# A change to a kernel

A Trainium2 kernel in raw Bass. Each change is traced through the code before it is run; then its result is given, and at the end why.

## The inputs

From the reference program:

~~~python
kernel_name = 'mk_recurrent_d2_jaxref_r4_14fd29'
~~~

The reference program's inputs, by name, type and shape:

~~~text
L0_attn_x: float32 [2, 2048, 256]
L0_attn_Wq: float32 [256, 256]
L0_attn_bq: float32 [256]
L0_attn_Wk: float32 [256, 256]
L0_attn_bk: float32 [256]
L0_attn_Wv: float32 [256, 256]
L0_attn_bv: float32 [256]
L0_attn_Wo: float32 [256, 256]
L0_attn_bo: float32 [256]
L0_attn_layerscale: float32 [256]
L0_ffn_router_weight: float32 [16, 256]
L0_ffn_e_bias: float32 [16]
L0_ffn_gate_w: float32 [16, 128, 256]
L0_ffn_up_w: float32 [16, 128, 256]
L0_ffn_down_w: float32 [16, 256, 128]
L0_ffn_sh_gate_w: float32 [256, 256]
L0_ffn_sh_up_w: float32 [256, 256]
L0_ffn_sh_down_w: float32 [256, 256]
L1_attn_k: float32 [2048, 256]
L1_attn_v: float32 [2048, 256]
L1_ffn_W1: float32 [1024, 256]
L1_ffn_b1: float32 [1024]
L1_ffn_W2: float32 [256, 1024]
L1_ffn_b2: float32 [256]
~~~

## The kernel

This version passes the check below. Parts that the changes do not touch are left out, as marked.

~~~python
from contextlib import ExitStack
import math
import concourse.bass as bass
from concourse import mybir
P = 128
D = 256
KC = D // P
B, S = 2, 2048
T = B * S
TT = T // P
G4 = 4
NCH = TT // G4
CW = G4 * P
E = 16
TOPK, GROUPS, GTOP = 4, 4, 2
# ... lines 16 to 20 left out
NSLOT = NSLOT_T * P
# ... lines 22 to 26 left out
F16 = mybir.dt.float16
# ... lines 28 to 31 left out
X_S = 64.0
# ... lines 33 to 44 left out
def build(nc, a, out):
    with ExitStack() as ctx:
        def sb(name, shape, dt=F32):
            return ctx.enter_context(nc.sbuf_tensor(name, shape, dt))
        def sem(name):
            return ctx.enter_context(nc.semaphore(name))
# ... lines 51 to 54 left out
        xg_d = dram("xg_d", [NSLOT, D])
# ... lines 56 to 67 left out
        xg_p, yg_p = (v.rearrange("(n m p) d -> n p m d", m=2, p=P) for v in (xg_d, yg_d))
        reg_x = sb("reg_x", [P, 8192])
        reg_qk = sb("reg_qk", [P, 8192])
        reg_v = sb("reg_v", [P, 4096])
        reg_e = sb("reg_e", [P, NE * 512 + NE * D])
        reg_w = sb("reg_w", [P, 3072])
        def f16(r, lo, n):
            return r[:, lo:lo + n].bitcast(F16)
        xT = [f16(reg_x, h * 4096, 4096).rearrange("p (k t) -> p k t", k=KC) for h in range(2)]
        qkT = [f16(reg_qk, h * 4096, 4096).rearrange("p (k t) -> p k t", k=2 * KC) for h in range(2)]
        qsT = [f16(reg_qk, h * 4096, 4096).rearrange("p (k t) -> p k t", k=KC) for h in range(2)]
        vp = [f16(reg_v, h * 2048, 2048).rearrange("p (t e) -> p t e", e=D) for h in range(2)]
        vb = vp
        GU_W, DN_W = NE * 512, NE * D
        gu_all = reg_e[:, 0:GU_W].bitcast(F16).rearrange("p (e h k c) -> p e h k c", h=2, k=KC, c=D)
        dn_all = reg_e[:, GU_W:GU_W + DN_W].bitcast(F16).rearrange("p (e h c) -> p e h c", h=2, c=D)
        gu = [gu_all[:, :, h, :, :] for h in range(2)]
        dn = [dn_all[:, :, h, :] for h in range(2)]
        wqkT = [sb(f"wqkT{h}", [P, KC, 2 * D], F16) for h in range(2)]
        woT = [sb(f"woT{h}", [P, KC, D], F16) for h in range(2)]
        wv = [sb(f"wv{h}", [P, KC, D], F16) for h in range(2)]
        wpT = [sb(f"wpT{h}", [P, KC, D], F16) for h in range(2)]
        kbT = [sb(f"kbT{h}", [P, KC, NB], F16) for h in range(2)]
        gram = [sb(f"gram{h}", [P, KC, D], F16) for h in range(2)]
        w1T = sb("w1T", [P, KC, FF], F16)
        w2T = sb("w2T", [P, FF // P, D], F16)
        rwT = [sb(f"rwT{h}", [P, KC, E], F16) for h in range(2)]
        bvf = sb("bvf", [P, KC])
        bvc = [sb(f"bvc{h}", [P, KC, 33], F16) for h in range(2)]
        bias3 = sb("bias3", [33, 3 * D])
        biasz = sb("biasz", [33, 3 * D], F16)
        ones33 = sb("ones33", [33, P], F16)
        onesf = sb("onesf", [P, P])
        ident = sb("ident", [P, P])
# ... lines 102 to 109 left out
        slot_i = sb("slot_i", [P, TOPK, TT], I32)
        w4 = sb("w4", [P, TOPK, TT])
        expert_of = sb("expert_of", [1, NSLOT_T], I32)
        before_h = sb("before_h", [P, P], F16)
        ones_h = sb("ones_h", [P, P], F16)
        sel_h = sb("sel_h", [P, TT * E], F16)
        tile_no = sb("tile_no", [1, NSLOT_T], I32)
        xr = sb("xr", [P, 4, D])
        xin = sb("xin", [P, 2, G4, D])
        stat = sb("stat", [P, 2, G4, 6])
        mv = sb("mv", [P, 2, G4, 2])
        ve = sb("ve", [P, 2, G4])
        rstd = sb("rstd", [P, 2, G4])
        nmr = sb("nmr", [P, 2, G4])
        nn2 = sb("nn2", [P, 2, G4])
        rn2 = sb("rn2", [P, 2, G4])
        att = reg_w[:, 0:1024].rearrange("p (r c) -> p r c", c=CW)
        ah = f16(reg_w, 1024, 1024).rearrange("p (r c) -> p r c", c=CW)
        al = f16(reg_w, 2048, 1024).rearrange("p (r c) -> p r c", c=CW)
        xn = reg_w[:, 0:2048].rearrange("p (b m d) -> p b m d", b=2, d=D)
        def inner_buffers(reg):
            return ([reg[:, 512 * i:512 * (i + 1)].rearrange("p (r c) -> p r c", c=D) for i in range(3)] +
                    [[f16(reg, 1536 + 256 * h, 256).rearrange("p (r c) -> p r c", c=D) for h in range(2)]])
        ex_buf, sh_buf = inner_buffers(reg_w), inner_buffers(reg_v)
        xgT = [f16(reg_w, 2048 + 512 * h, 512).rearrange("p (r k c) -> p r k c", r=2, k=KC) for h in range(2)]
        xs = xin[:, :, :, :].rearrange("p a (b m) d -> p (a b) m d", m=2)
        sres = reg_v[:, 2048:2560].rearrange("p (r d) -> p r d", d=D)
        yres = reg_qk[:, 0:1024].rearrange("p (r m d) -> p r m d", r=2, d=D)
        YR = 4
        yg = reg_e[:, 9216:9216 + YR * TOPK * D].rearrange("p (r k d) -> p r k d", r=YR, d=D)
        ysh = reg_e[:, 6144:6144 + YR * D].rearrange("p (r d) -> p r d", d=D)
# ... lines 141 to 146 stand in the diff
        junk = reg_e[:, 8192:8192 + G4 * D].rearrange("p (m d) -> p m d", d=D)
        st_vb = reg_e[:, 9216:9216 + 4096].rearrange("p (n d) -> p n d", d=D)
        scores, biased, masked, erank = (reg_w[:, 512 * i:512 * (i + 1)] for i in range(4))
        pair_s = reg_w[:, 2048:2816].rearrange("p (n q) -> p n q", q=6)
# ... lines 151 to 154 left out
        ebeat = reg_qk[:, :].rearrange("p (t x) -> p t x", x=E * E)
        cnt = [reg_qk[:, 512 * i:512 * (i + 1)].rearrange("p (t e) -> p t e", e=E) for i in range(3)]
        picks = [reg_qk[:, 2048 + 2048 * i:4096 + 2048 * i].rearrange("p (k t e) -> p k t e", k=TOPK, e=E)
                 for i in range(2)]
        slot_f = reg_qk[:, 6144:6272]
        small = [reg_qk[:, 6272 + 16 * i:6288 + 16 * i] for i in range(8)]
        upto = reg_qk[0:1, 2048:2048 + NSLOT_T * E].rearrange("p (j e) -> p j e", e=E)
        tile_f = reg_qk[0:1, 6400:6400 + NSLOT_T]
        exp_f = reg_qk[0:1, 6560:6560 + NSLOT_T]
        bank = [ctx.enter_context(nc.psum_tensor(f"bank{i}", [P, 512], F32)) for i in range(8)]
        s_bank, a_bank = bank[:4], bank[4:]
        x_all = reg_qk[:, :].rearrange("p (n m d) -> p n m d", m=G4, d=D)
# ... lines 167 to 177 left out
        kn = [[f16(reg_x, h * 4096 + k * 2048, 1024).rearrange("p (n d) -> p n d", d=D) for k in range(KC)]
              for h in range(2)]
        st_w = [reg_qk[:, 1024:3072], reg_qk[:, 3072:5120]]
        below = reg_qk[:, 5120:7168]
        w_sums = reg_qk[:, 7168:7168 + 2 * P].rearrange("p (q n) -> p q n", n=2)
# ... lines 183 to 186 left out
        def spread(ap, axis, n):
            shape = list(ap.shape)
            shape[axis] = n
            return ap.broadcast_to(shape)
        def one(ap, n):
            return ap[bass.ds(n, 1)].rearrange("o p m d -> p (o m) d")
        COUNTS_AT = 14
        def first_step(c):
            return isinstance(c, int) and c == 0
        def by(eng, n, m, body, head=0, pauses={}):
            for c in range(head):
                body(c, c % m, c // m, True)
            cuts = [head] + [c for c in pauses if c < n - m] + [n - m]
            for lo, hi in zip(cuts, cuts[1:]):
                if lo in pauses:
                    pauses[lo]()
                if hi > lo:
                    with eng.Fori(lo // m, hi // m) as g:
                        for i in range(m):
                            body(m * g + i, i, g, True)
            if n - m in pauses:
                pauses[n - m]()
            for i in range(m):
                body(n - m + i, i, n // m - 1, False)
        CR = 4
        def at(k):
            return k + 1 + CR
# ... lines 214 to 277 left out
        def w_bank(n):
            return a_bank[n % 3]
# ... lines 280 to 284 left out
        rex_ld = [sem(f"rex_ld{i}") for i in range(4)]
        q4_st = [sem(f"q4_st{i}") for i in range(2)]
        x_ld = [sem(f"x_ld{i}") for i in range(2)] + rex_ld + bk_ld
        X0 = 16
        xn_st = [sem(f"xn_st{i}") for i in range(2)] + q4_st
# ... lines 290 to 296 stand in the diff
        shared = (shx, sh_buf, bank[2:4])
        routed = (rex, ex_buf, bank[6:])
        shx_st = [sem(f"shx_st{i}") for i in range(2)]
        rex_st = [sem(f"rex_st{i}") for i in range(2)]
        zero_st = sem("zero_st")
# ... lines 302 to 305 left out
        xg_flat = xg_d.rearrange("(p r) d -> p (r d)", p=P)
        xr_ld = [sem(f"xr_ld{i}") for i in range(4)]
        xr_st = [sem(f"xr_st{i}") for i in range(4)]
        sh_ld, SH0 = xr_ld, 16 * (TT // 4)
        y_ld = [sem(f"y_ld{i}") for i in range(YR)]
# ... lines 311 to 313 left out
        q4 = {n: sem("q4_" + n) for n in ("m2", "x1", "mv", "ve", "rs", "nmr", "xn", "t1", "h1", "l1",
# ... lines 315 to 319 left out
        mx_first, mx_act, mx_hi, mx_lo, mx_second, mx_read, mx_evac = (
            sem("mx_" + n) for n in ("first", "act", "hi", "lo", "second", "read", "evac"))
        mx_st = [[sem(f"mx_st{n}{i}") for i in range(2)] for n in ("a", "f")]
        class Mix:
            def __init__(self, nch, nt, stat, mov, pass1, second, pass2, func, scale, bias, split):
# ... lines 325 to 331 left out
                self.first_done = mx_first
                self.act_done = mx_act
                self.hi_done = mx_hi
                self.lo_done = mx_lo
                self.second_done = mx_second
# ... lines 337 to 339 left out
                self.s0 = sum(m.nch // 2 for m in mixes if m.stored is self.stored)
# ... lines 341 to 354 left out
        at_mix = [Mix(S // CW, S // P,
                      lambda part, k, j: qkT[part][:, KC + k, j * P:(j + 1) * P],
                      lambda part, k, c: qkT[part][:, k, bass.ds(c * CW, CW)],
                      THREE, lambda part, j: vp[part][:, j, :], THREE,
                      ACT.Sigmoid, 1.0 / (X_S * X_S * math.sqrt(D)), lambda j: nlogs[:, 0:1], ATT_S)
                  for b in range(B)]
        ff_mix = Mix(NCH, FF // P,
                     lambda part, k, j: w1T[:, k, j * P:(j + 1) * P],
                     lambda part, k, c: xT[part][:, k, bass.ds(c * CW, CW)],
                     ((0, 0), (0, 1)), lambda part, j: w2T[:, j, :], ((0, 0), (1, 0)),
                     ACT.Gelu, 1.0 / X_S, lambda j: b1c[:, j:j + 1], GE_S)
        bk_mix = Mix(NCH, NB // P,
                     lambda part, k, j: kbT[part][:, k, j * P:(j + 1) * P],
                     lambda part, k, c: qsT[part][:, k, bass.ds(c * CW, CW)],
                     THREE, lambda part, j: vb[part][:, j, :], THREE,
                     ACT.Gelu, 1.0 / (QS_S * K_S), None, GE_S)
        bk_tanh, bk_silu = sem("bk_tanh"), sem("bk_silu")
# ... lines 372 to 378 stand in the diff
        end_mo = [(rex["ev"], at(NSLOT_T // 2 - 1))] + [(q, 16 * (NSLOT_T // 4) + 16) for q in rex_st]
        end_late = [(w_hi, BIAS_SLOT + len(late_jobs)), (w_lo, W_SLOTS + LATE_LO), (kn_step, 3 * KC)]
        end_q4 = [(q4["l2"], at(2 * NCH - 1))]
        VB_N = NB // P // NCH
# ... lines 383 to 385 left out
        def _(sp):
# ... lines 387 to 415 left out
            def store_shared(c, i, g, more):
                sp.wait_ge(shx["ev"], at(c))
                sp.dma_start(sh_t[bass.ds(c, 1)].rearrange("o p d -> p (o d)"), sres[:, i, :]
                             ).then_inc(shx_st[i], 16)
                if isinstance(c, int) and c < ZERO_DMAS:
                    zero_slots(c)
            sp.wait_ge(zero_src, 1)
# ... lines 423 to 433 stand in the diff
            def next_slots(c, r):
                sp.wait_ge(rex["xt"], at(c - 4))
                load_slots(c, r)
            for c in range(4):
                if c % 2 == 0:
                    sp.wait_ge(at_mix[0].stored[c // 2], at_mix[0].st(S // CW // 2))
# ... lines 440 to 451 left out
            by(sp, NSLOT_T // 2, 8, slots)
            gate(sp, end_mo)
            def load_shared(c, i):
                sp.dma_start(ysh[:, i, :], sh_t[bass.ds(c, 1)].rearrange("o p d -> p (o d)")
# ... lines 456 to 461 stand in the diff
            def load_x(n, i):
                sp.dma_start(xin[:, i, :, :], one(x_c, n)).then_inc(q4_ld[i], 16)
            def first_parts():
                for i in range(2):
# ... lines 466 to 468 left out
            def first_x(i):
                sp.wait_ge(at_mix[1].stored[i], at_mix[1].st(S // CW // 2))
                load_x(i, i)
            def combined(c, i, g, more):
                if isinstance(c, int) and c == TT - 2:
                    first_x(0)
                sp.wait_ge(cb_done, at(c))
                sp.dma_start(moe_t[bass.ds(c, 1)].rearrange("o p d -> p (o d)"), cres[:, i % 2, :]
                             ).then_inc(cb_st[i % 2], 16)
                if more:
                    load_shared(c + YR, i)
            by(sp, TT, YR, combined, pauses={TT - 8: first_parts})
            first_x(1)
            sp.dma_start(st_vb, rows(a["L1_attn_v"])).then_inc(ld["vb"], 16)
            for i in range(2):
                sp.wait_ge(cb_st[i], 16 * (TT // 2) + 16)
# ... lines 485 to 498 left out
            by(sp, NCH, 2, x1_out)
            for i in range(2):
                sp.wait_ge(q4_st[i], XN0 + 16 * (NCH // 2))
            by(sp, NCH, 2, store_mix(ff_mix, f_c, 0, lambda i: fbuf[i]))
# ... lines 503 to 513 left out
            by(sp, NCH, 2, out_rows)
            gate(sp, end_mix(bk_mix))
        @block.gpsimd
        def _(pool):
            pool.memset(ident[:, :], 0.0).then_inc(ident_zero, 1)
            pool.wait_ge(ident_zero, 1)
            pool.affine_select(out=ident[:, :], in_=ident[:, :], compare_op=ALU.not_equal, fill=1.0, base=0,
# ... lines 521 to 528 left out
            pool.wait_ge(ready_id, 5)
            pool.memset(zeros, 0.0).then_inc(zero_src, 1)
            open_(pool, ln["rs"], q4["m2"], q4["rs"], q4["rn"], pj["rs"])
            def ln_rows(c, i, g, more):
                pool.wait_ge(ln["ve"], at(c))
# ... lines 534 to 545 stand in the diff
                                        ).then_inc(y_ld[c % YR], 16)
            def gather(c):
                if c >= YR:
                    pool.wait_ge(cb_step, TOPK * (c - YR + 1) + CR)
                for k in range(TOPK):
# ... lines 551 to 581 left out
            for b in range(B):
                first_t = b * (S // P)
                if b == 1:
                    second_round()
                    gate(pool, end_mo)
                    gather(0)
                    gather(1)
                def qk_rows(c, i, g, more):
                    pool.wait_ge(pj["ve"], at(first_t + c))
# ... lines 591 to 604 stand in the diff
            def second_block(c, i, g, more):
                pool.wait_ge(q4["ve"], at(c))
                pool.wait_ge(q4["xn"], at(c - 2))
                pool.tensor_tensor(rstd[:, i, :], ve[:, i, :], mhalf[:, :], ALU.pow).then_inc(q4["rs"], 1)
            def query_norms(c, i, g, more):
# ... lines 610 to 625 left out
            by(pool, NCH, 2, both, head=2)
            query_norms(NCH - 1, 1, None, None)
        @block.tensor
        def _(pe):
# ... lines 630 to 636 stand in the diff
                if s == RW:
                    pe.wait_ge(ld["rw"], 16)
                    for k in range(KC):
                        mm = pe.transpose(w_bank(s)[:, k * E:(k + 1) * E], st_rw[:, k * P:(k + 1) * P], ident[0:E, 0:E])
                elif s < WP_SLOT:
                    need, blocks = jobs[s - 1][0:2]
                    pe.wait_ge(ld[need[0]], 16 * {"qk": 2, "o_v": 2, "sh": 3}[need[0]])
                    for n, b in enumerate(blocks):
                        mm = pe.transpose(w_bank(s)[:, n * P:(n + 1) * P], b, ident[:, :])
                elif s == WP_SLOT:
# ... lines 647 to 658 left out
            def turn(c, i, b, src, banks, done, free, ready):
                pe.wait_ge(ready[0], ready[1])
                pe.wait_ge(free[0], free[1])
                for m in range(2):
                    for k in range(KC):
                        mm = pe.transpose(banks[b][:, k * D + m * P:k * D + (m + 1) * P],
                                          src[:, 2 * b + m, k * P:(k + 1) * P], ident[:, :])
                mm.then_inc(done, 1)
            def route(c):
                pe.wait_ge(ln["lo"], at(2 * c + 1))
                pe.wait_ge(w_lo, RW + 1)
                for m in range(G4):
                    for n, (k, (x, y)) in enumerate([(k, p) for k in range(KC) for p in THREE]):
                        mm = pe.matmul(a_bank[3][:, bass.ds((c * G4 + m) * E, E)],
                                       xT[x][:, k, bass.ds(c * CW + m * P, P)], rwT[y][:, k, :],
                                       start=(n == 0), stop=(n == 5))
                mm.then_inc(rt_mm, 1)
            for c in range(NCH):
                for b in range(2):
                    turn(c, c % 2, b, xn4[c % 4], s_bank[2 * (c % 2):2 * (c % 2) + 2], ln["mm"],
# ... lines 679 to 684 left out
            def counts():
                pe.wait_ge(rt_sel, 1)
                pe.matmul(a_bank[2][:, :], before_h[:, :], sel_h[:, :], start=True, stop=True)
                pe.matmul(a_bank[3][:, :], ones_h[:, :], sel_h[:, :], start=True, stop=True).then_inc(rt_cnt, 1)
            def turn_inner(expert, c, i):
# ... lines 690 to 692 left out
                for e in range(2):
                    mm = pe.transpose(h_bank[i][:, e * P:(e + 1) * P], hh[:, i, e * P:(e + 1) * P], ident[:, :])
                mm.then_inc(m["tr"], 1)
            def shared_expert():
                def gate_up(c, i):
                    pe.wait_ge(shx["h"], at(c - 2))
                    for n, (kc, (x, y)) in enumerate([(kc, q) for kc in range(KC) for q in THREE]):
                        mm = pe.matmul(s_bank[i][:, :].rearrange("p (e c) -> p e c", e=2),
                                       xT[x][:, kc, bass.ds(c * P, P)], gu[y][:, E:NE, kc, :],
                                       start=(n == 0), stop=(n == 5))
                    mm.then_inc(shx["gu"], 1)
                def down(c, i):
                    pe.wait_ge(shx["lo"], at(c))
                    pe.wait_ge(shx["ev"], at(c - 2))
                    for n, (e, (x, y)) in enumerate([(e, q) for e in range(2) for q in THREE]):
                        mm = pe.matmul(a_bank[i][:, 0:D], sh_buf[3][x][:, i, e * P:(e + 1) * P], dn[y][:, E + e, :],
# ... lines 709 to 719 left out
                by(pe, TT, 2, step, pauses={COUNTS_AT: counts})
            def routed_experts():
                def turn_rows(c, r4, g):
                    pe.wait_ge(rex_ld[r4], X0 + 16 * g + 16)
                    pe.wait_ge(rex["xl"], at(c - 2))
                    for m in range(2):
                        for k in range(KC):
                            mm = pe.transpose(s_bank[2 + r4 % 2][:, k * D + m * P:k * D + (m + 1) * P],
                                              xs[:, r4, m, k * P:(k + 1) * P], ident[:, :])
                    mm.then_inc(rex["xt"], 1)
                def experts(c, n):
                    _, es = nc.values_load_multi_w_load_instructions(
                        expert_of[0:1, bass.ds(2 * c, 2 * n)], engines=(nc.tensor.engine,), min_val=0, max_val=E - 1,
# ... lines 733 to 743 left out
                def down(c, i, es):
                    pe.wait_ge(rex["lo"], at(c))
                    pe.wait_ge(rex["ev"], at(c - 2))
                    for m in range(2):
                        for n, (x, y) in enumerate(THREE):
                            mm = pe.matmul(a_bank[i][:, m * D:(m + 1) * D], ex_buf[3][x][:, i, m * P:(m + 1) * P],
                                           dn[y][:, bass.ds(es[m], 1), :].rearrange("p o h -> p (o h)"),
# ... lines 751 to 770 left out
                by(pe, NSLOT_T // 2, 4, step)
            def split_expert(k):
                if k in EX_AT:
# ... lines 774 to 776 left out
                    for n, w in enumerate(blocks):
                        mm = pe.transpose(bank[3][:, n * P:(n + 1) * P], w, ident[:, :])
                    mm.then_inc(ex["turned"], 1)
            def mix(m, at_step=None):
# ... lines 781 to 789 left out
                def second(c, i, j):
# ... lines 791 to 794 left out
                    for q in range(G4):
                        for n, (x, y) in enumerate(m.pass2):
                            part = (ah, al)[x]
                            mm = pe.matmul(a_bank[2 * i + q // 2][:, (q % 2) * D:(q % 2 + 1) * D],
# ... lines 799 to 803 left out
                def chunk(c, i, g, more):
                    for j in range(m.nt):
                        if j + 2 < m.nt:
                            first(c, j + 2)
                        elif more or i == 0:
# ... lines 809 to 814 left out
                by(pe, m.nch, 2, chunk, head=2 if at_step else 0)
            def late_round():
                pe.wait_ge(kn_step, 3 * KC)
                for j, (blocks, hi, lo, scale) in enumerate(late_jobs):
# ... lines 819 to 822 left out
                    for n, w in enumerate(blocks):
                        mm = pe.transpose(bank[j % 8][:, n * P:(n + 1) * P], w, ident[:, :])
# ... lines 825 to 828 left out
            for b in range(B):
                first_t = b * (S // P)
# ... lines 831 to 834 left out
                def project(t, i):
                    pe.wait_ge(pj["qkn"], at(first_t + t - 4))
                    pe.matmul(s_bank[i % 4][:, :], ones33[:, :], biasz[:, 0:2 * D], start=True, stop=False)
                    for n, (k, (x, y)) in enumerate([(k, p) for k in range(KC) for p in THREE]):
                        mm = pe.matmul(s_bank[i % 4][:, :], xT[x][:, k, bass.ds(b * S + t * P, P)], wqkT[y][:, k, :],
                                       start=False, stop=(n == 5))
                    pe.wait_ge(pj["vlo"], at(first_t + t - 2))
                    v_ps = a_bank[2 + i % 2][:, 0:D]
                    pe.matmul(v_ps, ones33[:, :], biasz[:, 2 * D:3 * D], start=True, stop=False)
                    for n, (k, (x, y)) in enumerate([(k, p) for k in range(KC) for p in THREE]):
# ... lines 845 to 862 stand in the diff
                if b == 0:
                    pe.wait_ge(mx_act, at(at_mix[0].step(S // CW - 1, S // P - 1)))
                    gate(pe, end_ex)
                    routed_experts()
                    before = end_mo
            pe.wait_ge(mx_evac, at(at_mix[1].ch(S // CW - 2)))
            def turn1(c, i):
                for b in range(2):
                    turn(c, i, b, xn[:, i, :, :], s_bank[0:2], q4["t1"],
                         (q4["l1"], at(2 * (c - 1) + b)), (q4["xn"], at(c)))
            def turn2(c, i):
                for b in range(2):
                    turn(c, i, b, qsb[i], s_bank[2:4], q4["t2"],
                         (q4["l2"], at(2 * (c - 1) + b)), (q4["qs"], at(c)))
            def second_block(c, i, g, more):
                pe.wait_ge(q4["l1"], at(2 * c + 1))
                pe.wait_ge(q4["nn"], at(c - 1))
                for m in range(G4):
                    for n, (k, (x, y)) in enumerate([(k, p) for k in range(KC) for p in THREE]):
                        mm = pe.matmul(a_bank[m][:, 0:D], xT[x][:, k, bass.ds(c * CW + m * P, P)], gram[y][:, k, :],
# ... lines 883 to 888 left out
            for k in range(KC):
                seq = [(m, p) for m in range(NB // P) for p in THREE]
                for n, (m, (x, y)) in enumerate(seq):
                    mm = pe.matmul(a_bank[0][:, k * D:(k + 1) * D], kn[x][m // KN][:, m % KN, k * P:(k + 1) * P],
# ... lines 893 to 896 left out
            by(pe, NCH, 2, second_block, head=2)
            turn2(NCH - 1, 1)
            gate(pe, end_q4)
            mix(ff_mix)
            pe.wait_ge(vb_lo, NCH)
            mix(bk_mix)
# ... lines 903 to 909 stand in the diff
                act.dma_start(dst, src, **how).then_inc(ld["small"], 16)
            act.wait_ge(consts, 1)
            for n, name in enumerate(("L0_attn_bq", "L0_attn_bk")):
                for r in (0, 32):
# ... lines 914 to 919 left out
            def weights_hi(s):
# ... lines 921 to 923 left out
                if s == RW:
                    copy(rwT[0][:, :, :], w_bank(s)[:, 0:2 * E].rearrange("p (k c) -> p k c", k=KC), WQK_S, w_hi)
                elif s == WP_SLOT:
                    copy(wpT[0][:, :, :], w_ps(s), WP_S / (WQK_S * WO_S), w_hi)
                else:
                    copy(jobs[s - 1][2], w_ps(s), jobs[s - 1][4], w_hi)
                if s == WO_SLOT:
                    copy(wv[0][:, :, :], st_wv, WQK_S, nat_hi)
            def hi_of(c, i, b, banks, dst, scale, turned, done):
                act.wait_ge(turned, at(2 * c + b))
                copy(dst[0][:, :, bass.ds(c * CW + b * D, D)], banks[b][:, :].rearrange("p (k c) -> p k c", k=KC),
                     scale, done)
            def norm(i, done):
                for m in range(G4):
                    ins = act.activation(xn[:, i, m, :], xin[:, i, m, :], ACT.Identity, bias=nmr[:, i, m:m + 1],
                                         scale=rstd[:, i, m:m + 1])
                ins.then_inc(done, 1)
            def norm_x(c):
                i = c % 2
                act.wait_ge(ln["nmr"], at(c))
# ... lines 944 to 946 left out
                for m in range(G4):
                    ins = act.activation(xn4[c % 4][:, m, :], x_all[:, c, m, :], ACT.Identity,
                                         bias=nmr[:, i, m:m + 1], scale=rstd[:, i, m:m + 1])
# ... lines 950 to 952 left out
            for c in range(NCH):
# ... lines 954 to 956 left out
                for b in range(2):
                    hi_of(c, i, b, s_bank[2 * i:2 * i + 2], xT, X_S, ln["mm"], ln["hi"])
# ... lines 959 to 962 left out
            act.activation(scores[:, :], a_bank[3][:, :], ACT.Sigmoid, scale=1.0 / QK_PS).then_inc(rt_sig, 1)
# ... lines 964 to 970 left out
            def inner_hi(expert, c, i):
                m, (sg, t1, hh, hT), h_bank = expert
                act.wait_ge(m["tr"], at(c))
                act.wait_ge(m["dn"], at(c - 2))
                copy(hT[0][:, i, :], h_bank[i][:, 0:D], 1.0, m["hi"])
            def shared_expert():
                def rows_out(c, i, g):
                    act.wait_ge(shx["dn"], at(c))
                    act.wait_ge(shx_st[i], 16 * g + 16)
                    copy(sres[:, i, :], a_bank[i][:, 0:D], 1.0 / (H_S * WQK_S), shx["ev"])
# ... lines 981 to 987 left out
                by(act, TT, 2, step, head=2)
                rows_out(TT - 1, 1, TT // 2 - 1)
            def routed_experts():
                def rows_hi(c, i):
                    act.wait_ge(rex["xt"], at(c))
                    act.wait_ge(rex["gu"], at(c - 2))
                    copy(xgT[0][:, i, :, :], s_bank[2 + i][:, :].rearrange("p (k c) -> p k c", k=KC), X_S, rex["xh"])
                def rows_out(c, i, g):
                    act.wait_ge(rex["dn"], at(c))
                    act.wait_ge(rex_st[i % 2], 32 * g + 16 * (i // 2) + 16)
                    copy(yres[:, i % 2, :, :], a_bank[i % 2][:, :].rearrange("p (m d) -> p m d", m=2),
                         1.0 / (H_S * WQK_S), rex["ev"])
                def step(c, i, g, more):
# ... lines 1001 to 1003 left out
                    if more or i == 0:
                        rows_hi(c + 3, 1 - i % 2)
                    if not first_step(c):
                        rows_out(c - 1, (i + 3) % 4, g if i else g - 1)
                for c in range(3):
                    rows_hi(c, c % 2)
                sigmoid_gate(routed, 0, 0)
                by(act, NSLOT_T // 2, 4, step, head=4)
                rows_out(NSLOT_T // 2 - 1, 3, NSLOT_T // 8 - 1)
            def experts_sigmoid(t, r):
                act.wait_ge(cb_step, TOPK * (t + 1) + CR)
                act.wait_ge(cb_done, at(t - 2))
                act.activation(sgc[:, r, :], cres[:, r, :], ACT.Sigmoid).then_inc(cb_sig, 1)
            def expert_hi(c, j):
                n = EX_AT.get(S // P * c + j - 3)
                if n is not None:
                    act.wait_ge(ex["turned"], at(n))
                    copy(ex_job(n)[2][0], side_ps, WQK_S, ex["hi"])
            def sigmoid_step(c, j):
                if j % 2 == 0 and not (first_step(c) and j < 4):
                    experts_sigmoid(c * (S // P // 2) + j // 2 - 2, j // 2 % 2)
            def store_rows(b, c, i):
                act.wait_ge(mx_evac, at(at_mix[b].ch(c)))
                act.dma_start(one(s0_c, b * (S // CW) + c), xin[:, i, :, :]).then_inc(at_mix[b].stored[i], 16)
            def mix(m, at_chunk=None, store=None, at_step=None):
                def chunk(c, i, g, more):
                    for j in range(m.nt):
                        if j == 6 and at_chunk:
                            at_chunk(c, i, g)
                        if j == 6 and store is not None and not first_step(c):
# ... lines 1034 to 1041 left out
                by(act, m.nch, 2, chunk, head=2 if store is not None else 0)
# ... lines 1043 to 1045 left out
                if store is not None:
# ... lines 1047 to 1049 left out
            for b in range(B):
                first_t = b * (S // P)
                gate(act, before)
                if b == 1:
                    for j, (blocks, hi, lo, scale) in enumerate(late_jobs):
                        act.wait_ge(w_turned, W_SLOTS + j + 1)
                        copy(hi, job_ps(j), scale, w_hi)
                    gate(act, end_late)
                def values_hi(t, i):
                    act.wait_ge(pj["mm"], at(first_t + t))
                    copy(vp[0][:, bass.ds(t, 1), :].rearrange("p o e -> p (o e)"), a_bank[2 + i % 2][:, 0:D],
# ... lines 1061 to 1067 stand in the diff
                    ins.then_inc(pj["qkn"], 1)
                def rows_hi(t, i, g, more):
                    if more or i < 2:
# ... lines 1071 to 1083 stand in the diff
                if b == 0:
                    routed_experts()
                    before = end_mo
            gate(act, before)
            def hi_rows(c, i):
                for b in range(2):
                    hi_of(c, i, b, s_bank[0:2], xT, X_S, q4["t1"], q4["h1"])
# ... lines 1091 to 1093 left out
            def norm_x1(c, i):
                act.wait_ge(q4["nmr"], at(c))
# ... lines 1096 to 1105 left out
            def second_block(c, i, g, more):
                hi_rows(c, i)
                if not (isinstance(c, int) and c < 2):
# ... lines 1109 to 1115 left out
            copy(gram[0][:, :, :], a_bank[0][:, :].rearrange("p (k c) -> p k c", k=KC), GRAM_S / (K_S * K_S), gram_hi)
            by(act, NCH, 2, second_block, head=2)
# ... lines 1118 to 1121 left out
            def bank_hi(c, i, g):
                act.wait_ge(ld["vb"], 16)
                rows_c = bass.ds(c * VB_N, VB_N)
                copy(vb[0][:, rows_c, :], st_vb[:, rows_c, :], K_S, vb_hi)
# ... lines 1126 to 1131 left out
        @block.vector
        def _(dve):
            dve.memset(bias3[:, :], 0.0)
            dve.memset(ones33[:, :], X_S)
# ... lines 1136 to 1142 stand in the diff
            def low(out_ap, in_ap, scale, hi_ap, done=None):
                ins = dve.scalar_tensor_tensor(out=out_ap, in0=in_ap, scalar=scale, in1=hi_ap, op0=ALU.mult,
                                               op1=ALU.subtract)
                if done is not None:
                    ins.then_inc(done, 1)
            def weights_lo(s):
                if s < BIAS_SLOT:
                    dve.wait_ge(w_hi, s + 1)
                if s == RW:
                    low(rwT[1][:, :, :], w_bank(s)[:, 0:2 * E].rearrange("p (k c) -> p k c", k=KC), WQK_S,
                        rwT[0][:, :, :], w_lo)
                elif s < WP_SLOT:
                    low(jobs[s - 1][3], w_ps(s), jobs[s - 1][4], jobs[s - 1][2], w_lo)
                elif s == WP_SLOT:
                    low(wpT[1][:, :, :], w_ps(s), WP_S / (WQK_S * WO_S), wpT[0][:, :, :], w_lo)
                else:
# ... lines 1159 to 1165 left out
                    low(biasz[32:33, :], bias3[32:33, :], WQK_S, biasz[32:33, :], w_lo)
                if s == WO_SLOT:
                    dve.wait_ge(nat_hi, 1)
                    low(wv[1][:, :, :], st_wv, WQK_S, wv[0][:, :, :], nat_lo)
            def value_bias():
# ... lines 1171 to 1177 left out
                low(bvc[1][:, :, :], bvt[:, :, :], 1.0, bvc[0][:, :, :], bv_step)
            def moments(src, n, i, c, q, eps):
# ... lines 1180 to 1182 left out
                for m in range(n):
                    ins = dve.bn_aggr(mv[:, i, m, :], stat[:, i, m, :])
                ins.then_inc(q["mv"], 1)
                dve.wait_ge(q["mv"], at(c))
                dve.tensor_scalar(ve[:, i, 0:n], mv[:, i, 0:n, 1], eps, None, ALU.add).then_inc(q["ve"], 1)
# ... lines 1188 to 1190 left out
            def low_of(c, i, b, banks, dst, scale, his, done):
                dve.wait_ge(his, at(2 * c + b))
                cols = bass.ds(c * CW + b * D, D)
                low(dst[1][:, :, cols], banks[b][:, :].rearrange("p (k c) -> p k c", k=KC), scale,
                    dst[0][:, :, cols], done)
            def shifts(c, i, q, per=1):
                dve.wait_ge(q["rs"], at(c))
                dve.wait_ge(q["xn"], at(per * (c - 1) - 1))
                dve.scalar_tensor_tensor(out=nmr[:, i, :], in0=mv[:, i, :, 0], scalar=-1.0, in1=rstd[:, i, :],
                                         op0=ALU.mult, op1=ALU.mult).then_inc(q["nmr"], 1)
# ... lines 1201 to 1203 left out
            for c in range(NCH):
# ... lines 1205 to 1209 left out
                for b in range(2):
                    low_of(c, i, b, s_bank[2 * i:2 * i + 2], xT, X_S, ln["hi"], ln["lo"])
# ... lines 1212 to 1221 left out
            def ranks(vals, n, beat, rank, xs, ts):
# ... lines 1223 to 1232 left out
                for t in range(0, TT, ts):
                    ins = dve.tensor_reduce(rank[:, t:t + ts, :], bt[:, t:t + ts, :, :], AXX, ALU.add)
                    if t + ts < TT:
                        yield
                step(ins)
            def routing():
# ... lines 1239 to 1259 left out
                dve.tensor_scalar(sel_h[:, :], erank[:, :], TOPK - 0.5, None, ALU.is_lt).then_inc(rt_sel, 1)
# ... lines 1261 to 1322 left out
            def inner(expert, c, i):
# ... lines 1324 to 1330 left out
                dve.wait_ge(m["tr"], at(c - 2))
# ... lines 1332 to 1376 left out
            def combine(c, j):
                if j % 2 == 0:
                    return
                t, r, y = c * (S // P // 2) + j // 2, j // 2 % 2, j // 2 % YR
                pair, turn = c * (S // P // 4) + j // 4, c * (S // P // 2 // YR) + j // 2 // YR
                if not first_step(t):
                    experts_silu(t - 1, 1 - r)
                dve.wait_ge(sh_ld[y], SH0 + 16 * turn + 16)
                dve.wait_ge(y_ld[y], 16 * TOPK * turn + 16 * TOPK)
                dve.wait_ge(cb_st[r], 16 * pair + 16)
                acc = ysh[:, y, :]
                for k in range(TOPK):
                    last = k == TOPK - 1
                    dve.scalar_tensor_tensor(
                        out=cres[:, r, :] if last else acc, in0=yg[:, y, k, :],
                        scalar=w4[:, k, bass.ds(t, 1)], in1=acc, op0=ALU.mult, op1=ALU.add).then_inc(cb_step, 1)
                    if not last:
                        dve.wait_ge(cb_step, TOPK * t + k + 1 + CR)
            def mix(m, evac, at_chunk=None, at_step=None):
                def split(c, j):
# ... lines 1397 to 1402 left out
                    low(al[:, j % 4, :], att[:, j % 2, :], m.split, ah[:, j % 4, :], m.lo_done)
# ... lines 1404 to 1422 left out
                by(dve, m.nch, 2, chunk, head=2 if at_step is expert_lo else 0)
            def expert_lo(c, j):
                n = EX_AT.get(S // P * c + j - 2)
                if n is not None:
                    hi, lo = ex_job(n)[2]
                    dve.wait_ge(ex["hi"], at(n))
                    low(lo, side_ps, WQK_S, hi, ex["lo"])
            def two(ap):
                return spread(ap[:, :].rearrange("p (o d) -> p o d", o=1), 1, 2)
            def half(h, i):
                return a_bank[2 * i + h][:, :].rearrange("p (o d) -> p o d", o=2)
# ... lines 1434 to 1446 left out
            for b in range(B):
                first_t = b * (S // P)
                gate(dve, before)
                if b == 1:
                    for j, (blocks, hi, lo, scale) in enumerate(late_jobs[:LATE_LO]):
                        dve.wait_ge(w_hi, BIAS_SLOT + j + 1)
                        low(lo, job_ps(j), scale, hi, w_lo)
                    gate(dve, end_late)
                def row_moments(t, i):
                    dve.wait_ge(pj["mm"], at(first_t + t))
                    dve.wait_ge(pj["qkn"], at(first_t + t - 2))
                    moments(lambda m: s_bank[i % 4][:, m * D:(m + 1) * D], 2, i % 2, first_t + t, pj, EPS * QK_PS * QK_PS)
                    dve.wait_ge(pj["vhi"], at(first_t + t))
                    rows_t = bass.ds(t, 1)
                    low(vp[1][:, rows_t, :].rearrange("p o e -> p (o e)"), a_bank[2 + i % 2][:, 0:D], V_S / VP_PS,
                        vp[0][:, rows_t, :].rearrange("p o e -> p (o e)"), pj["vlo"])
                def shift_qk(t, i):
                    dve.wait_ge(pj["rs"], at(first_t + t))
                    dve.scalar_tensor_tensor(out=nmr[:, i % 2, 0:2], in0=mv[:, i % 2, 0:2, 0], scalar=-1.0,
                                             in1=rstd[:, i % 2, 0:2], op0=ALU.mult, op1=ALU.mult
                                             ).then_inc(pj["nmr"], 1)
                def rows_lo(t, i, g, more):
                    if more or i < 3:
# ... lines 1470 to 1479 stand in the diff
                by(dve, S // P, 4, rows_lo)
                gate(dve, end_pj[b])
                mix(at_mix[b], evac_attention, at_step=combine if b == 1 else expert_lo)
                if b == 1:
                    experts_silu(TT - 1, (TT - 1) % 2)
# ... lines 1485 to 1494 left out
            def lo_rows(c, i):
                for b in range(2):
                    low_of(c, i, b, s_bank[0:2], xT, X_S, q4["h1"], q4["l1"])
# ... lines 1498 to 1500 left out
            def second_block(c, i, g, more):
# ... lines 1502 to 1507 left out
                for m in range(G4):
                    ins = dve.tensor_tensor_reduce(out=junk[:, m, :], in0=a_bank[m][:, 0:D], in1=xn[:, i, m, :],
                                                   scale=1.0 / (X_S * GRAM_S * NB), scalar=0.0, op0=ALU.mult,
# ... lines 1511 to 1518 left out
            for i in range(2):
                dve.wait_ge(cb_st[i], 16 * (TT // 2) + 16)
# ... lines 1521 to 1524 left out
            low(gram[1][:, :, :], a_bank[0][:, :].rearrange("p (k c) -> p k c", k=KC), GRAM_S / (K_S * K_S),
                gram[0][:, :, :], gram_lo)
            by(dve, NCH, 2, second_block, head=2)
# ... lines 1528 to 1536 left out
            def bank_lo(c, i, g):
                dve.wait_ge(vb_hi, at(c))
                rows_c = bass.ds(c * VB_N, VB_N)
                low(vb[1][:, rows_c, :], st_vb[:, rows_c, :], K_S, vb[0][:, rows_c, :], vb_lo)
# ... lines 1541 to 1560 left out
def kernel(**inputs):
# ... lines 1562 to 1571 left out
    result = nc.dram_tensor("out_0_dram", (B, S, D), F32, kind="ExternalOutput").ap()
# ... lines 1573 to 1575 left out
~~~

## The check

Each version is built for the chip and then run in the instruction-level simulator with its race detector on. The run must end, and the outputs must be finite and agree with the reference within bounds. A version can fail by a data race, a semaphore race, a deadlock, NaN or inf, wrong values, a read of memory that it has not written, or a refusal by the build. The simulator fills memory that was never written with NaN and refuses most reads of bytes that still belong to an earlier tile.

## Change 1, to the kernel above

~~~diff
--- before.py
+++ after.py
@@ -141,6 +141,8 @@
         cres = reg_e[:, 8704:9216].rearrange("p (r d) -> p r d", d=D)
         sgc = reg_e[:, 4096:4608].rearrange("p (r d) -> p r d", d=D)
         qkn = reg_w[:, 0:1024].rearrange("p (r c) -> p r c", c=2 * D)
+        qk_rows2 = f16(reg_w, 1024, 1024).rearrange("p (r h c) -> p r h c", r=2, h=2)
+        qkT_all = reg_qk[:, :].bitcast(F16).rearrange("p (x t) -> p x t", t=S)
         buf_e = [reg_e[:, i * 1024:(i + 1) * 1024].rearrange("p (m d) -> p m d", d=D) for i in range(8)]
         sin, gin, qsb = buf_e[0:2], buf_e[2:4], buf_e[6:8]
         fbuf, tbuf, gl, xl = buf_e[0:2], buf_e[2:4], buf_e[4:6], buf_e[6:8]
@@ -290,7 +292,8 @@
         XN0 = 16 * (NCH // 4)
         ln = {n: sem("ln_" + n) for n in ("mv", "ve", "rs", "nmr", "xn", "mm", "hi", "lo")}
         rt_mm, rt_sig, rt_step, rt_done = sem("rt_mm"), sem("rt_sig"), sem("rt_step"), sem("rt_done")
-        pj = {n: sem(f"pj_{n}") for n in ("mm", "mv", "ve", "rs", "nmr", "qkn", "vhi", "vlo", "tr", "thi", "tlo")}
+        pj = {n: sem(f"pj_{n}") for n in ("mm", "mv", "ve", "rs", "nmr", "qkn", "vhi", "vlo", "qhi", "qlo")}
+        qk_turned = [sem(f"qk_turned{i}") for i in range(2)]
         steps = ("xt", "xh", "xl", "gu", "sig", "t1", "h", "tr", "hi", "lo", "dn", "ev")
         shx = {n: sem("shx_" + n) for n in steps[3:]}
         rex = {n: sem("rex_" + n) for n in steps}
@@ -372,7 +375,8 @@
         block = ctx.enter_context(nc.Block())
         end_x = [(ln["lo"], at(2 * NCH - 1)), (w_lo, W_SLOTS)] + [(q, XN0) for q in xn_st]
         end_ex = [(ex["lo"], at(EX_JOBS - 1)), (ex["hi"], at(EX_JOBS - 1))]
-        end_pj = [[(pj[n], at((b + 1) * (S // P) - 1)) for n in ("tlo", "vlo")] for b in range(B)]
+        end_pj = [[(pj[n], at((b + 1) * (S // P) - 1)) for n in ("qlo", "vlo")] +
+                  [(q, 16 * (b + 1) * (S // P // 2)) for q in qk_turned] for b in range(B)]
         end_sc = [(q, 16 * TT) for q in xr_st]
         end_sh = [(shx["ev"], at(TT - 1))] + [(q, 16 * (TT // 2) + 16) for q in shx_st]
         end_rt = [(rt_done, 1)] + end_sh
@@ -423,11 +427,23 @@
             by(sp, TT, 2, store_shared, head=ZERO_DMAS)
             for q in xn_st:
                 sp.wait_ge(q, XN0)
+            def turn_qk(b):
+                def turn(t, i, g, more):
+                    sp.wait_ge(pj["qlo"], at(b * (S // P) + t))
+                    sp.dma_start_transpose(qkT_all[:, :, bass.ds(t * P, P)],
+                                           qk_rows2[:, i, :, :].rearrange("p h c -> p (h c)")
+                                           ).then_inc(qk_turned[i], 16)
+                by(sp, S // P, 2, turn)
             def load_xr(c, i, g, more):
                 if not first_step(g):
                     sp.wait_ge(xr_st[i], 16 * TOPK * g)
                 sp.dma_start(xr[:, i, :], xn_t[bass.ds(c, 1)].rearrange("o p d -> p (o d)")).then_inc(xr_ld[i], 16)
-            by(sp, TT, 4, load_xr, head=4)
+            for c in range(4):
+                load_xr(c, c, 0, True)
+            turn_qk(0)
+            with sp.Fori(1, TT // 4) as g:
+                for i in range(4):
+                    load_xr(4 * g + i, i, g, True)
             gate(sp, end_sc)
             def load_slots(c, r):
                 sp.dma_start(xs[:, r, :, :], one(xg_p, c)).then_inc(rex_ld[r], 16)
@@ -456,6 +472,7 @@
                              ).then_inc(sh_ld[i], 16)
             for c in range(YR):
                 load_shared(c, c)
+            turn_qk(1)
             def load_parts(n, i):
                 sp.dma_start(gin[i], one(moe_c, n)).then_inc(g_ld[i], 16)
                 sp.dma_start(sin[i], one(s0_c, n)).then_inc(g_ld[i], 16)
@@ -534,12 +551,14 @@
                 pool.wait_ge(ln["xn"], at(2 * (c - 2) + 1))
                 pool.tensor_tensor(rstd[:, i, :], ve[:, i, :], mhalf[:, :], ALU.pow).then_inc(ln["rs"], 1)
             by(pool, NCH, 2, ln_rows)
-            def scatter(c, i, g):
-                pool.wait_ge(xr_ld[i], 16 * g + 16)
+            def scatter_row(c, k):
+                at_slot = bass.IndirectOffsetOnAxis(ap=slot_i[:, k, c:c + 1], axis=0)
+                pool.indirect_dma_start(out=xg_d, out_offset=at_slot, in_=xr[:, c % 4, :], in_offset=None
+                                        ).then_inc(xr_st[c % 4], 16)
+            def scatter(c):
+                pool.wait_ge(xr_ld[c % 4], 16 * (c // 4) + 16)
                 for k in range(TOPK):
-                    at_slot = bass.IndirectOffsetOnAxis(ap=slot_i[:, k, c:c + 1], axis=0)
-                    pool.indirect_dma_start(out=xg_d, out_offset=at_slot, in_=xr[:, i, :], in_offset=None
-                                            ).then_inc(xr_st[i], 16)
+                    scatter_row(c, k)
             def gather_row(c, k):
                 at_slot = bass.IndirectOffsetOnAxis(ap=slot_i[:, k, c:c + 1], axis=0)
                 pool.indirect_dma_start(out=yg[:, c % YR, k, :], out_offset=None, in_=yg_d, in_offset=at_slot
@@ -591,14 +610,19 @@
                     pool.wait_ge(pj["qkn"], at(first_t + c - 2))
                     pool.tensor_tensor(rstd[:, i, 0:2], ve[:, i, 0:2], mhalf[:, 0:2], ALU.pow
                                        ).then_inc(pj["rs"], 1)
-                    if b == 1 and isinstance(c, int) and c < (YR - 2) * TOPK:
+                    if b == 0:
+                        if c % TOPK == 0:
+                            pool.wait_ge(xr_ld[c // TOPK], 16)
+                        scatter_row(c // TOPK, c % TOPK)
+                    elif isinstance(c, int) and c < (YR - 2) * TOPK:
                         gather_row(2 + c // TOPK, c % TOPK)
-                by(pool, S // P, 2, qk_rows, head=(YR - 2) * TOPK if b == 1 else 0)
                 if b == 0:
                     gate(pool, end_rt)
                     pool.wait_ge(zero_st, 16 * ZERO_DMAS)
-                    for c in range(TT):
-                        scatter(c, c % 4, c // 4)
+                by(pool, S // P, 2, qk_rows, head=(YR - 2) * TOPK if b == 1 else S // P - 2)
+                if b == 0:
+                    for c in range(S // P // TOPK, TT):
+                        scatter(c)
                 else:
                     for c in range(YR, TT):
                         gather(c)
@@ -630,7 +654,7 @@
             pe.wait_ge(ready_id, 5)
             pe.wait_ge(consts, 1)
             open_(pe, ln["mm"], ex["turned"], *(m[n] for m in (shx, rex) for n in ("gu", "tr", "dn")), rex["xt"], q4["t1"], q4["gm"], q4["t2"],
-                  pj["mm"], pj["tr"], mx_first, mx_second)
+                  pj["mm"], mx_first, mx_second)
             def turn_weights(s):
                 if s >= 3:
                     pe.wait_ge(w_lo, s - 2)
@@ -845,18 +869,7 @@
                         mm = pe.matmul(v_ps, xT[x][:, k, bass.ds(b * S + t * P, P)], wpT[y][:, k, :],
                                        start=False, stop=(n == 5))
                     mm.then_inc(pj["mm"], 1)
-                def turn_qk(t, i, g, more):
-                    if more or i == 0:
-                        project(t + 3, i + 3)
-                    pe.wait_ge(pj["qkn"], at(first_t + t))
-                    pe.wait_ge(pj["tlo"], at(first_t + t - 2))
-                    for n in range(2 * KC):
-                        mm = pe.transpose(a_bank[i % 2][:, n * P:(n + 1) * P], qkn[:, i % 2, n * P:(n + 1) * P],
-                                          ident[:, :])
-                    mm.then_inc(pj["tr"], 1)
-                for t in range(3):
-                    project(t, t)
-                by(pe, S // P, 4, turn_qk)
+                by(pe, S // P, 4, lambda t, i, g, more: project(t, i))
                 gate(pe, end_pj[b])
                 mix(at_mix[b], split_expert if b == 0 else None)
                 before = end_mix(at_mix[b])
@@ -903,7 +916,7 @@
         @block.scalar
         def _(act):
             open_(act, ln["xn"], ln["hi"], ex["hi"], *(m[n] for m in (shx, rex) for n in ("sig", "hi", "ev")), rex["xh"], cb_sig, q4["xn"], vb_hi, q4["h1"], q4["qs"], q4["h2"], bk_tanh,
-                  pj["qkn"], pj["vhi"], pj["thi"], mx_act)
+                  pj["qkn"], pj["vhi"], pj["qhi"], mx_act)
             def copy(out_ap, in_ap, scale, done):
                 act.activation(out_ap, in_ap, ACT.Copy, scale=scale).then_inc(done, 1)
             def load_small(dst, src, **how):
@@ -1061,7 +1074,7 @@
                          V_S / VP_PS, pj["vhi"])
                 def norm_rows(t, i):
                     act.wait_ge(pj["nmr"], at(first_t + t))
-                    act.wait_ge(pj["tr"], at(first_t + t - 2))
+                    act.wait_ge(pj["qlo"], at(first_t + t - 2))
                     for n in range(2):
                         ins = act.activation(qkn[:, i % 2, n * D:(n + 1) * D], s_bank[i % 4][:, n * D:(n + 1) * D],
                                              ACT.Identity, bias=nmr[:, i % 2, n:n + 1], scale=rstd[:, i % 2, n:n + 1])
@@ -1071,13 +1084,15 @@
                         values_hi(t + 2, i + 2)
                     if more or i < 3:
                         norm_rows(t + 1, i + 1)
-                    act.wait_ge(pj["tr"], at(first_t + t))
-                    copy(qkT[0][:, :, bass.ds(t * P, P)], a_bank[i % 2][:, :].rearrange("p (k c) -> p k c", k=2 * KC),
-                         X_S, pj["thi"])
+                    turns = b * (S // P // 2) + (0 if g is None else 2 * g + i // 2)
+                    if not (isinstance(t, int) and t < 2 and b == 0):
+                        act.wait_ge(qk_turned[i % 2], 16 * turns)
+                    act.wait_ge(pj["qkn"], at(first_t + t))
+                    copy(qk_rows2[:, i % 2, 0, :], qkn[:, i % 2, :], X_S, pj["qhi"])
                 values_hi(0, 0)
                 values_hi(1, 1)
                 norm_rows(0, 0)
-                by(act, S // P, 4, rows_hi)
+                by(act, S // P, 4, rows_hi, head=4)
                 gate(act, end_pj[b])
                 mix(at_mix[b], store=b, at_step=sigmoid_step if b == 1 else expert_hi)
                 before = end_mix(at_mix[b])
@@ -1136,7 +1151,7 @@
             dve.memset(onesf[:, :], 1.0)
             dve.memset(nlogs[:, :], -math.log(S)).then_inc(consts, 1)
             open_(dve, ex["lo"], *(ln[n] for n in ("mv", "ve", "nmr", "lo")),
-                  *(pj[n] for n in ("mv", "ve", "nmr", "vlo", "tlo")),
+                  *(pj[n] for n in ("mv", "ve", "nmr", "vlo", "qlo")),
                   *(m[n] for m in (shx, rex) for n in ("t1", "h", "lo")), rex["xl"], cb_step, cb_done,
                   *(q4[n] for n in ("x1", "mv", "ve", "nmr", "l1", "nn", "l2")), bk_silu,
                   mx_hi, mx_lo, mx_read, mx_evac)
@@ -1470,10 +1485,8 @@
                         shift_qk(t + 1, i + 1)
                     if more or i < 2:
                         row_moments(t + 2, i + 2)
-                    dve.wait_ge(pj["thi"], at(first_t + t))
-                    cols = bass.ds(t * P, P)
-                    low(qkT[1][:, :, cols], a_bank[i % 2][:, :].rearrange("p (k c) -> p k c", k=2 * KC), X_S,
-                        qkT[0][:, :, cols], pj["tlo"])
+                    dve.wait_ge(pj["qhi"], at(first_t + t))
+                    low(qk_rows2[:, i % 2, 1, :], qkn[:, i % 2, :], X_S, qk_rows2[:, i % 2, 0, :], pj["qlo"])
                 row_moments(0, 0)
                 row_moments(1, 1)
                 shift_qk(0, 0)
~~~

### Trace

1. Hunks in order.
- Views: `qk_rows2` over reg_w words 1024..2047; `qkT_all` over all of reg_qk.
- `pj` loses tr/thi/tlo and gains qhi/qlo; `qk_turned[2]` is new.
- `end_pj` waits on qlo, vlo and both `qk_turned`.
- SP: `turn_qk(b)` with DMA transposes. Call 0 stands after four `load_xr`, call 1 after four `load_shared`. The remaining `load_xr` become `Fori(1, TT // 4)`.
- Pool: `scatter_row`; rows 0..3 move into `qk_rows` for b=0, and the gates move ahead of it.
- PE: the transposes into a_bank[0..1] go; `project` alone is looped.
- Act: `norm_rows` waits on qlo; `rows_hi` copies qkn into `qk_rows2` half 0; head=4.
- DVE: `low` writes half 1 and increments qlo. The `open_` lists follow the renames.

2. Shapes. reg_w has 3072 words; 1024..2047 hold 2048 f16, which is r=2, h=2, c=512. qkn holds words 0..1023, so the two are disjoint. reg_qk has 8192 words, 16384 f16, so t=2048 gives x=8. `qkT[h]` begins at f16 element h*8192 with four planes of 2048, so plane x equals h*4+k. The input row is h*512+k*128+p, so column block x goes to plane x and partition p. Output [128, 8, 128] and input [128, 1024] have equal counts, and the layout is the one the matmuls read. The scale X_S is kept, so hi and lo equal the old values.

3. Is the transpose legal? The Trainium skill's DMA page asks for SP or Act as issuer, an SBUF destination, 2-byte elements, partitions in multiples of 16 and 32-byte alignment. SP issues it, F16 is 2 bytes, there are 128 rows, and column offsets are 256 bytes. How the builder takes a three-dimensional destination with a loop-variable offset is not printed. That remains a residual doubt, not a finding.

4. Could two transpose streams overlap? The skill warns of silent corruption between streams. All printed transposes are on SP; Act issues plain `dma_start`, and Pool's indirect DMAs carry no transpose. One stream exists.

5. Semaphore values for `qk_turned`. SP: t=0 adds to [0], t=1 to [1], t=2 to [0]; eight each per b, so 128 and then 256. `end_pj` asks 16*(b+1)*8 = 128 and 256.
Act at b=0: t=0,1 skip. t=2 has g=0, i=2, turns=1, wait [0]>=16, which is transpose 0. t=6 has g=1, i=2, turns=3, wait 48, transposes 0, 2, 4. t=15 has g=3, i=3, turns=7, wait 112, up to transpose 13. At b=1, t=0 waits 128.
Each is exactly the previous user of the slot.

6. Can two DMAs on one `qk_turned` mix their partial increments? Transpose t+2 is issued after qlo(t+2), which follows qhi(t+2), which follows Act's wait for transpose t. At most one is in flight per semaphore, so the counts are unambiguous.

7. qkn and row ordering. Act's `norm_rows(t)` overwrites slot t%2 after qlo(t-2). That DVE subtraction itself waited on qhi(t-2), so both readers are done. Act's copy waits on `pj["qkn"]` for t, so the same-engine read-after-write is covered. `low` waits on qhi(t) before reading half 0; its half 1 was last read by transpose t-2, which preceded qhi(t). SP reads both halves after qlo(t).

8. Is there a cycle? Trip t=0: values_hi and norm_rows(0) are done; `rows_hi(0)` needs mm(2), whose `project` waits on vlo(0) and an opened qkn(-2). `norm_rows(1)` needs nmr(1) from DVE's `rows_lo(0)` opening, and qlo(-1), which is at(-1)=4, met by the opening on the assumption that `open_` adds CR. Its body is left out.
Middle t=6: `norm_rows(7)` needs qlo(5), from DVE's `rows_lo(5)` fed by qhi(5). DVE's `row_moments(8)` needs qkn(6) and vhi(8), both before Act's wait for qhi(6)'s slot. qhi(6) needs transpose 4, which needs qlo(4).
Last t=15: no further norm or moments; qhi(15) waits for transpose 13. Every edge goes to earlier work.

9. PE alone. `project(t)` now runs as `by(pe, 16, 4, ...)` from t=0. It reuses s_bank[t%4] after qkn(t-4), and DVE's moments on that bank precede its nmr and so qkn. It reuses a_bank[2+t%2] after vlo(t-2), which follows vhi. The removed transposes leave a_bank[0..1] idle, and no printed wait on tr, thi or tlo remains.

10. Does SP reach `turn_qk(0)` in time? Before it stand `store_shared`, the xn_st waits and four `load_xr` with g=0, so `first_step(g)` skips xr_st. None needs the projection. At b=1, `gate(sp, end_mo)` and four loads precede; the other engines gate on end_mo too. SP then holds back first_parts and combined, but these belong to the later mix. `combine` finds its first four sh_ld loads already issued.

11. Pool at b=0. head=14 gives c=0..13 as integers, `cuts` is [14, 14], and the tail gives 14 and 15, so `c // TOPK` and `slot_i` slices are static. c=0 waits xr_ld[0]>=16; c=12 waits xr_ld[3]>=16. Those loads are issued before `turn_qk(0)`. Had SP kept all loads first, xr_st would have mattered; it does not.
Scatter then starts at row 16//4=4, waiting xr_ld[0]>=32. SP's g=1 load waits xr_st[0]>=64, which the four in-loop scatters supply. The total is 8 rows * 4 * 16 = 512 = 16*TT, as `end_sc` asks.

12. Do the moved Pool gates deadlock or admit early reads? end_rt is rt_done and shared-expert completion; zero_st comes from SP's earlier `store_shared`. Neither uses projection results, and slot_i is complete before the first scatter. The gate stands before `by(...)`, so zero fill precedes every scatter.

13. Reg_w and reg_qk hazards at both ends. New bytes reg_w 1024..2047 overlap biased/masked/erank slots, ex_buf and ah. Act's write follows pj nmr, from DVE after its routing; for b=1 it follows end_mo, whose last `rex["ev"]` follows PE's final read of ex_buf. After projection, `end_pj` includes both `qk_turned`, so ah writes wait for the DMA's reads.
The DMA write into reg_qk comes after qlo, hence after the gates of Act and DVE. yres stores are in end_mo. PE reads of qkT from b=0's mix precede routed dn in its in-order queue, and so precede end_mo. The initial `before` (lines left out) is an unseen gate here.

14. Is PE's read of qkT ordered against DMA landing? `gate(pe, end_pj[b])` waits the full 128 or 256 on both semaphores. The skill says only the full count means that all the data landed; that is what is asked.

15. Weighing. No race, wrong count or cycle was found. The riskiest new access is the DMA write of `qkT_all` read by the mix; the `qk_turned` terms in `end_pj` close it. The remaining risk is builder acceptance of the eight-plane transpose, and the unseen gates. The forecast is that the version passes.

Verdict before the run: it passes the check (chance of passing: 70 in 100).

### Result

The version passed the check. It also gave the right result on a Trainium2 chip.

## Why change 1 passed

A near version deadlocked:

~~~text
DeadlockException: Deadlock detected!
simulate(): machine quiescent with 20 timeline(s) still parked — deadlock:
  Core 0: DVE waits for PL, PL waits for SP, SP waits for DVE.
  The program has branches, so an instruction said to be still to come may never run.
  Core 0: DVE is stuck at I-12156 (TensorScalarPtr, kernel.py:1476): pj_rs (Sem158) is 5 and must be >= 6. PL I-819 (TensorTensor, kernel.py:607) would add 1, but comes 3 instructions after I-815, where PL is stuck; 26 more instructions would add to it.
  Core 0: PL is stuck at I-815 (RegisterMove, jus
~~~

From that version to this one:

~~~diff
--- before.py
+++ after.py
@@ -435,10 +435,14 @@
                                            ).then_inc(qk_turned[i], 16)
                 by(sp, S // P, 2, turn)
-            turn_qk(0)
             def load_xr(c, i, g, more):
                 if not first_step(g):
                     sp.wait_ge(xr_st[i], 16 * TOPK * g)
                 sp.dma_start(xr[:, i, :], xn_t[bass.ds(c, 1)].rearrange("o p d -> p (o d)")).then_inc(xr_ld[i], 16)
-            by(sp, TT, 4, load_xr, head=4)
+            for c in range(4):
+                load_xr(c, c, 0, True)
+            turn_qk(0)
+            with sp.Fori(1, TT // 4) as g:
+                for i in range(4):
+                    load_xr(4 * g + i, i, g, True)
             gate(sp, end_sc)
             def load_slots(c, r):
~~~

The easiest break is a cycle over SP's program order. In `qk_rows` for b=0, Pool now waits `xr_ld[c // TOPK]` at 16 before scattering rows 0 to 3, while SP's `turn_qk(0)` waits `qlo`, which DVE can give only as Pool supplies `rs`. The line that keeps it right is `for c in range(4): load_xr(c, c, 0, True)` standing before `turn_qk(0)`. The other loads cannot all stand before it, since from row 5 on they wait for scatters that Pool issues only after some of its transposes.

The near version put `turn_qk(0)` ahead of every `load_xr`. Its message names DVE waiting for PL, PL for SP, SP for DVE. `pj_rs` is 5, which is at(0), and 6, at(1), is wanted. So Pool gave `rs` for its first row and is stuck just after, at I-815, likely on `xr_ld[0]`. DVE is likely in `shift_qk(1)`, which `rows_lo(0)` runs before the `low` that increments `qlo`, and SP likely waits for that increment. The rule, from the code: SP issues in program order, so a DMA placed behind a wait cannot feed what that wait depends on.

Buffer reuse holds through `qk_turned`: Act's wait counts the slot's earlier transposes exactly, and `end_pj` asks 128, then 256.

The trace in hindsight. The forecast was right. Steps 10 and 11 decide it: step 11 finds that rows 0 to 3 need loads "issued before `turn_qk(0)`", and step 10 that nothing ahead of them on SP needs the projection. Steps 5 and 6 correctly close slot reuse and semaphore mixing.

Step 13 has one false detail: "overlap biased/masked/erank slots". `biased` is words 512 to 1023, so only `masked` (1024 to 1535) and `erank` (1536 to 2047) overlap 1024 to 2047; the ordering argument is unaffected.

The doubt in step 3, builder acceptance of the three-dimensional transpose destination, is settled by the run and by the chip result. Step 8 rested on the unseen `open_`, step 12 on the unseen `zero_slots`, and step 13 on unseen gates.

To carry over. When a loop of waits is added to an in-order DMA queue, and another engine's new wait sits inside the chain feeding that loop, check which loads must be issued before the loop and which must stay after it.
